# A change to a kernel

A Trainium2 kernel in raw Bass. Each change is traced through the code before it is run; then its result is given, and at the end why.

## The kernel

This version passes the check below. Parts that the changes do not touch are left out, as marked.

~~~python
import math
from contextlib import ExitStack
import numpy as np
import concourse.bass as bass
from concourse import mybir
P = 128
ALU = mybir.AluOpType
ACT = mybir.ActivationFunctionType
F32 = mybir.dt.float32
FR = mybir.dt.float32r
BF16 = mybir.dt.bfloat16
I32 = mybir.dt.int32
U32 = mybir.dt.uint32
AX_X = mybir.AxisListType.X
MAGIC = 1.5 * 2.0 ** 23
EPS = 1e-5
class Turn:
    def __init__(self, i, c, u=2):
        self.i, self.c, self.u = i, c, u
    def plus(self, d):
        return Turn(self.i, self.c + d, self.u)
    def times(self, m, d=0):
        return self.i * (self.u * m) + (self.c * m + d)
    @property
    def n(self):
        return self.times(1)
    def slot(self, ring):
        return self.c % ring
    def round(self, ring):
        return self.i * (self.u // ring) + self.c // ring
    @property
    def par(self):
        return self.slot(2)
    @property
    def half(self):
        return self.round(2)
    def n_from(self, first):
        return not isinstance(self.i, int) or self.n >= first
    def within(self, end):
        return not isinstance(self.i, int) or 0 <= self.n < end
def xattn_ffn_kernel(nc, x, ctx_in, pos, Wq, Wkv, Wout, bout, Wg, W1, W2, W3, out):
    B, N, D = x.shape
    CD = ctx_in.shape[2]
    E, H, _ = W1.shape
    TOKENS = B * N
    T = TOKENS // P
    KC = D // P
    HEADS, HD = 32, 8
    RG = 4
    GH = 4
    GW = GH * HD
    TR = 4
    SCALE = float(np.float32(1.0) / np.sqrt(np.float32(HD)))
    H2 = 64
    HP = P + H2
    RC = TOKENS + P
    NBLK = 2 * TOKENS // P + E - 1
    SPARE = E - 1
    NPAIR = T + 6
    RW = D + 1
    NOWHERE = 1 << 20
# ... lines 62 to 66 left out
    routed = nc.dram_tensor("routed_rows", (E * RC + SPARE * P, RW), F32, kind="Internal").ap()
    results = nc.dram_tensor("result_rows", (2 * TOKENS, D), F32, kind="Internal").ap()
    with ExitStack() as es:
        def sb(name, shape, dt=F32):
            return es.enter_context(nc.sbuf_tensor(name, shape, dt))
        def sem(name):
            return es.enter_context(nc.semaphore(name))
        ps_s = es.enter_context(nc.psum_tensor("logit_banks", [P, RG * 512], F32))
        ps_qkv = es.enter_context(nc.psum_tensor("qkv_banks", [P, 1024], F32))
        ps_nd = es.enter_context(nc.psum_tensor("bank6", [P, 512], F32))
        ps_tr = es.enter_context(nc.psum_tensor("bank7", [P, 512], F32))
# ... lines 78 to 129 left out
        dest = sb("dest", [P, T, 2])
        pad_row = sb("pad_row", [P, RW])
        wq_raw = sb("wq_raw", [P, KC, D])
        wkv_raw = sb("wkv_raw", [P, 2 * D])
# ... lines 134 to 158 left out
        blk_row = sb("blk_row", [1, NBLK])
        cnt_i = sb("cnt_i", [1, E], I32)
        row_i = sb("row_i", [1, NBLK], I32)
        RB = 8
        xb = sb("xb", [P, RB, RW])
        act_h = sb("act_h", [P, 2, H])
        gated = sb("gated", [P, 2, HP + H2])
        kqT_third = sb("kqT_third", [P, 512])
        blk_dest = sb("blk_dest", [P, RB], I32)
        wdiff = sb("wdiff", [P, T])
        wexp = sb("wexp", [P, T])
        wsum = sb("wsum", [P, T])
        wtop = sb("wtop", [P, 2, T])
        with ExitStack() as attention:
            def early(name, shape):
                return attention.enter_context(nc.sbuf_tensor(name, shape, F32))
# ... lines 175 to 182 left out
        def kqT(t):
            return kqT_ring[t.slot(3)].rearrange("p (x n) -> p x n", x=4)
        ms = mid[:, 2048:3072]
        rope_b, rot = mid[:, 3072:3584], mid[:, 3584:4096]
        w12_lo = sb("w12_lo", [P, E, KC, 2 * H], FR)
        w3_lo = sb("w3_lo", [P, E, D], FR)
        x_hi = sb("x_hi", [P, 2, D], FR)
        x_lo = sb("x_lo", [P, 2, D], FR)
        h_hi = sb("h_hi", [P, 2, 2, P], FR)
        h_lo = sb("h_lo", [P, 2, 2, P], FR)
        wqk_in = sem("wqk_in")
        wqk_ready = sem("wqk_ready")
        pos_in = sem("pos_in")
        w_in = sem("w_in")
        wf1_in = sem("wf1_in")
        wf2_in = sem("wf2_in")
        wf3_in = sem("wf3_in")
        in_tile = [sem("in_even"), sem("in_odd")]
        pool_const = sem("pool_const")
        pool_step = sem("pool_step")
        dve_const = sem("dve_const")
        dve_step = sem("dve_step")
        rope_tables = sem("rope_tables")
        wt_done = sem("wt_done")
        waits_over = sem("waits_over")
        wt_hi = sem("wt_hi")
        wt_sb = sem("wt_sb")
        stats1_done, mv1_done, xn_done, xb_done = (sem(s) for s in ("stats1_done", "mv1_done", "xn_done", "xb_done"))
        eps_done, rstd_done, negmean_done, bias_done, std_done = (
            sem(s) for s in ("eps_done", "rstd_done", "negmean_done", "bias_done", "std_done"))
        xT_done, xT_sb, qk_done, v_done, v_sb = (sem(s) for s in ("xT_done", "xT_sb", "qk_done", "v_done", "v_sb"))
        rope_done, rot_done = sem("rope_done"), sem("rot_done")
        kqT_done, kqT_sb, km_done, qm_done = (sem(s) for s in ("kqT_done", "kqT_sb", "km_done", "qm_done"))
        s_done, max_done, mT_done, mT_sb, ms_in, st_done, exp_done, pv_done = (
            sem(s) for s in ("s_done", "max_done", "mT_done", "mT_sb", "ms_in", "st_done", "exp_done", "pv_done"))
        gate_x_done, gate_done = sem("gate_x_done"), sem("gate_done")
        wg_in, wg_centred, wout_T, wout_T_sb, bout_T, bout_T_sb, gate_w, gate_w_sb = (
            sem(s) for s in ("wg_in", "wg_centred", "wout_T", "wout_T_sb", "bout_T", "bout_T_sb", "gate_w", "gate_w_sb"))
        rden_done, norm_done, out_done, x1_done = (sem(s) for s in ("rden_done", "norm_done", "out_done", "x1_done"))
        stats2_done, mv2_done = sem("stats2_done"), sem("mv2_done")
        x2c_done = sem("x2c_done")
        top_done, rank_done, rank_read, slot_done = (
            sem(s) for s in ("top_done", "rank_done", "rank_read", "slot_done"))
        route_step = sem("route_step")
        chosen_done = sem("chosen_done")
        scattered = [sem(f"scattered{n}") for n in range(TR)]
        spare_in = sem("spare_in")
        cnt_done, cnt_i_done, tab_step, row_done, pad_in, pad2_in = (
            sem(s) for s in ("cnt_done", "cnt_i_done", "tab_step", "row_done", "pad_in", "pad2_in"))
        blk_in = [sem(f"blk_in{n}") for n in range(RB)]
        bT_hi, hT_hi = sem("bT_hi"), sem("hT_hi")
        bT_done, bT_sb, h_done, silu_done, gated_done, hT_done, hT_sb, y_done, y_copied = (
            sem(s) for s in ("bT_done", "bT_sb", "h_done", "silu_done", "gated_done", "hT_done", "hT_sb",
                             "y_done", "y_copied"))
        y_out = [sem(f"y_out{n}") for n in range(RB)]
        dest_done = sem("dest_done")
        wdiff_done, wexp_done, wtop_done = sem("wdiff_done"), sem("wexp_done"), sem("wtop_done")
        wg_done, wg_sb = sem("wg_done"), sem("wg_sb")
        y_back = [sem(f"y_back{n}") for n in range(4)]
        half_done, o_done = sem("half_done"), sem("o_done")
        o_stored = [sem(f"o_stored{n}") for n in range(4)]
        N_POOL_CONST, N_DVE_CONST, N_W = 9, 11, 2
        NWT = 2 * E * KC + E
        SLOT_BANKS = (0, 4, 4, 0, 4, 4, 0, 0, 4, 4, 0, 0)
        NWA = sum(SLOT_BANKS)
        NWB = NWT - 10
        wt_banks = [banks[0], banks[1], banks[2], banks[3]]
        ps_h, ps_y, ps_hT = banks[0:2], banks[2:4], banks[4:6]
        woutT, boutT = late[:, 0:512], late[:, 512:768]
        y_sb = w12a[:, 0:RB, :]
        y_in = mid[:].rearrange("p (v k a d) -> p v k a d", v=4, k=2, a=2)
        o_sb = late[:, 0:2048].rearrange("p (v a d) -> p v a d", v=4, a=2)
        y_half = rope_a[:].rearrange("p (a d) -> p a d", a=2)
        def weight_bank(n):
            if n < E * KC:
                return 1, n // KC, n % KC
            if n < E * KC + E:
                return 3, n - E * KC, 0
            n -= E * KC + E
            return 2, n // KC, n % KC
        def weight_copy(n):
            kind, e, c = weight_bank(n)
            ps = wt_banks[n % 4]
            if kind == 3:
                rest = w3_hi[H2:P, e, 1, :]
                return (w3_hi[:, e].rearrange("p c d -> p (c d)"), ps[:, 0:2 * D],
                        [(w3_lo[:, e], ps[:, 0:D], w3_hi[:, e, 0, :]), (rest, ps[H2:P, D:2 * D], rest)])
            first = 0 if kind == 1 else H
            hi = w12_hi[:, e, c, first:first + H]
            return hi, ps[:, 0:H], [(w12_lo[:, e, c, first:first + H], ps[:, 0:H], hi)]
        def is_first(t, ahead):
            return isinstance(t.i, int) and t.c == -ahead
        def unrolled(t):
            return isinstance(t.i, int)
        def banks_of(t, slot):
            if not isinstance(t.i, int) or t.c < T:
                return range(0)
            k = (t.c - T) * 4 + slot
            return range(sum(SLOT_BANKS[:k]), sum(SLOT_BANKS[:k + 1]))
        block = es.enter_context(nc.Block())
        def apart(eng):
            eng.sem_inc(waits_over, 1)
        def wait_past(eng, semaphore, value):
            if not (isinstance(value, int) and value <= 0):
                eng.wait_ge(semaphore, value)
        def pipeline(body):
            def do(stage, t, *args):
                if t.within(T):
                    stage(t, *args)
            for c in range(-6, T + 4):
                body(do, Turn(0, c, TR))
        def blocks(eng, body, after, prepare=None):
            def do(stage, b):
                if b.within(NBLK):
                    stage(b)
            for c in range(NBLK + after):
                if prepare and c > RB and c < NBLK and (c - 2) % RB == 0:
                    prepare(c - 2)
                body(do, Turn(0, c, RB))
        def pad_experts(eng, first, padded):
            eng.wait_ge(cnt_i_done, 1)
            counts = [eng.alloc_register(f"count{first + n}") for n in range(E // 2)]
            eng.load(counts, cnt_i[0:1, first:first + E // 2])
            for n, reg in enumerate(counts):
                rows = eng.snap(reg, min_val=0, max_val=TOKENS)
                eng.dma_start(routed[bass.ds(rows + (first + n) * RC, P), :], pad_row[:]).then_inc(padded, 16)
        def last_weights(do_banks, stage, prepare=lambda: None):
            do_banks(range(NWA, NWA + 4))
            prepare()
            do_banks(range(NWA + 4, NWB))
            stage(Turn(0, 0, RB))
            do_banks(range(NWB, NWB + 4))
            stage(Turn(0, 1, RB))
            do_banks(range(NWB + 4, NWT))
        def upto(value):
            return min(value, T) if isinstance(value, int) else value
        def upto2(value):
            return min(value, 2 * T) if isinstance(value, int) else value
        @block.sync
        def _(sp):
            def load_tile(t):
                wait_past(sp, xb_done, t.n - 1)
                wait_past(sp, xT_done, t.n - 1)
                sp.dma_start(x_sb[:, t.par, :], x_rows[bass.ds(t.times(P), P), :]).then_inc(in_tile[t.par], 16)
                sp.dma_start(ctx_sb[:, t.par, :], ctx_rows[bass.ds(t.times(P), P), :]).then_inc(in_tile[t.par], 16)
            load_tile(Turn(0, 0, TR))
            sp.dma_start(wg_raw[:], Wg).then_inc(wg_in, 16)
            sp.dma_start(wq_raw[:], Wq.rearrange("(c p) n -> p c n", p=P)).then_inc(wqk_in, 16)
            sp.dma_start(wkv_raw[:], Wkv).then_inc(wqk_in, 16)
            sp.dma_start(pos_sb[:], pos_rows).then_inc(pos_in, 16)
            load_tile(Turn(0, 1, TR))
            sp.dma_start(bout_sb[:], bout.rearrange("(a n) -> a n", a=1).broadcast_to([P, D])).then_inc(w_in, 16)
            sp.dma_start(wout_sb[:, :, 0:D], Wout.rearrange("(c p) n -> p c n", p=P)).then_inc(w_in, 16)
            def load_ffn(c):
                if c == 2:
                    sp.dma_start(w12a[:], W1[:, 0:P, :].rearrange("e h d -> h e d")).then_inc(wf1_in, 16)
                if c == 4:
                    sp.dma_start(w12b[:], W1[:, P:H, :].rearrange("e h d -> h e d")).then_inc(wf1_in, 16)
                if c in (6, 8):
                    k = (c - 6) // 2
                    sp.dma_start(w3_raw[:, k, :, 0:H], W3[:, k * P:(k + 1) * P, :].rearrange("e p h -> p e h"))\
                        .then_inc(wf3_in, 16)
                    sp.dma_start(w3_raw[:, k, :, HP:HP + H - P],
                                 W3[:, k * P:(k + 1) * P, P:H].rearrange("e p h -> p e h")).then_inc(wf3_in, 16)
                if 10 <= c < 10 + SPARE:
                    r0 = E * RC + (c - 10) * P
                    sp.dma_start(routed[r0:r0 + P, :], pad_row[:]).then_inc(spare_in, 16)
            def send_max(t):
                sp.wait_ge(mT_sb, t.n + 1)
                wait_past(sp, st_done, t.times(2))
                for r in range(RG):
                    sp.dma_start(ms[32 * r:32 * r + 1, :].rearrange("a (g n) -> a g n", n=P),
                                 mT[8 * r:8 * r + 8, t.par, :]).then_inc(ms_in, 16)
            def body(do, t):
                do(send_max, t.plus(1))
                if t.n_from(-4):
                    do(load_tile, t.plus(6))
                if t.c == 2:
                    sp.wait_ge(pool_const, N_POOL_CONST)
                load_ffn(t.c)
            pipeline(body)
            sp.wait_ge(wt_done, E * KC)
            sp.dma_start(w12a[:], W2[:, 0:P, :].rearrange("e h d -> h e d")).then_inc(wf2_in, 16)
            sp.dma_start(w12b[:], W2[:, P:H, :].rearrange("e h d -> h e d")).then_inc(wf2_in, 16)
            pad_experts(sp, 0, pad_in)
            sp.wait_ge(row_done, 1)
            sp.wait_ge(pad_in, 16 * (E // 2))
            sp.wait_ge(pad2_in, 16 * (E // 2))
            sp.wait_ge(spare_in, 16 * SPARE)
            for par in range(TR):
                sp.wait_ge(scattered[par], 32 * (T // TR))
            def load_block(b):
                wait_past(sp, bT_done, b.n - RB + 1)
                apart(sp)
                wait_past(sp, dest_done, b.n - RB + 1)
                apart(sp)
                row = sp.value_load(row_i[0:1, bass.ds(b.n, 1)], min_val=0, max_val=E * RC + (SPARE - 1) * P)
                sp.dma_start(xb[:, b.slot(RB), :], routed[bass.ds(row, P), :]).then_inc(blk_in[b.slot(RB)], 16)
            blocks(sp, lambda do, b: do(load_block, b), 0)
            for n in range(RB):
                sp.wait_ge(y_out[n], 16 * ((NBLK - n + RB - 1) // RB))
            back = results.rearrange("(k r) d -> k r d", k=2)
            def load_results(i, u):
                for k in range(2):
                    r0 = i * (8 * P) + u * 2 * P
                    sp.dma_start(y_in[:, u, k], back[k, bass.ds(r0, 2 * P), :].rearrange("(a p) d -> p a d", p=P))\
                        .then_inc(y_back[u], 16)
            for u in range(4):
                load_results(0, u)
            with sp.Fori(1, T // 8) as i:
                for u in range(4):
                    sp.wait_ge(o_done, i * 8 + (2 * u - 6))
                    apart(sp)
                    load_results(i, u)
        @block.gpsimd
        def _(pool):
            nc.gpsimd.memset(minus_half[:], -0.5).then_inc(pool_const, 1)
            nc.gpsimd.memset(ident[:], 0.0).then_inc(pool_step, 1)
            nc.gpsimd.memset(mask32[:], 1.0).then_inc(pool_step, 1)
            nc.gpsimd.memset(tri[:], 1.0).then_inc(pool_step, 1)
            nc.gpsimd.memset(pad_row[:], 0.0).then_inc(pool_step, 1)
            pool.wait_ge(pool_step, 4)
            nc.gpsimd.affine_select(out=ident[:], in_=ident[:], compare_op=ALU.not_equal, fill=1.0, base=0,
                                    pattern=[[-1, P]], channel_multiplier=1).then_inc(pool_const, 1)
            nc.gpsimd.affine_select(out=mask32[:], in_=mask32[:], compare_op=ALU.is_ge, fill=0.0, base=0,
                                    pattern=[[-4, 32]], channel_multiplier=1).then_inc(pool_step, 1)
            pool.wait_ge(pool_step, 5)
            nc.gpsimd.affine_select(out=mask32[:], in_=mask32[:], compare_op=ALU.is_ge, fill=0.0, base=3,
                                    pattern=[[4, 32]], channel_multiplier=-1).then_inc(pool_const, 1)
            nc.gpsimd.affine_select(out=tri[:], in_=tri[:], compare_op=ALU.is_gt, fill=0.0, base=0,
                                    pattern=[[1, P]], channel_multiplier=-1).then_inc(pool_const, 1)
            nc.gpsimd.iota(dest_i[:], [[P, T], [TOKENS, 2]], base=0, channel_multiplier=1).then_inc(pool_const, 1)
            nc.gpsimd.iota(iota_ei[:], [[1, E]], base=0, channel_multiplier=0).then_inc(pool_const, 1)
            nc.gpsimd.iota(jrow_i[:], [[1, NBLK]], base=0, channel_multiplier=0).then_inc(pool_const, 1)
            nc.gpsimd.memset(pad_row[:, D:RW], float(NOWHERE)).then_inc(pool_const, 1)
            nc.gpsimd.memset(onesrow[:], 1.0).then_inc(pool_const, 1)
            def pair(t):
# ... lines 420 to 440 left out
            def normalise_x(t):
                pool.wait_ge(negmean_done, t.n + 1)
                wait_past(pool, xT_done, t.n - 1)
                nc.gpsimd.tensor_scalar(xn[:, t.par, :], x_sb[:, t.par, :], negmean[:, t.n, 0:1],
                                        rstd[:, t.n, 0:1], ALU.add, ALU.mult).then_inc(xn_done, 1)
            def add_bias(t):
                pool.wait_ge(w_in, 16 * N_W)
                nc.gpsimd.tensor_tensor(xres[:, bass.ds(t.n, 1), :].rearrange("p a d -> p (a d)"),
                                        x_sb[:, t.par, :], bout_sb[:], ALU.add).then_inc(xb_done, 1)
            def mask_keys(t):
# ... lines 451 to 457 left out
            def scatter(t):
                pool.wait_ge(slot_done, t.n + 1)
                pool.wait_ge(x2c_done, t.n + 1)
                for k in range(2):
                    nc.gpsimd.indirect_dma_start(
                        routed[:, :], bass.IndirectOffsetOnAxis(ap=slots[:, t.slot(TR), k:k + 1], axis=0),
                        xs[:, t.slot(TR), k, :], None).then_inc(scattered[t.slot(TR)], 16)
            def rotate(t):
                pool.wait_ge(rope_done, t.n + 1)
                wait_past(pool, kqT_done, t.n)
                nc.gpsimd.tensor_tensor(rot[:], rope_a[:], rope_b[:], ALU.add).then_inc(rot_done, 1)
            pool.wait_ge(dve_const, N_DVE_CONST)
            def body(do, t):
                do(rotate, t.plus(2))
                if t.plus(4).within(T) or t.plus(-2).within(T):
                    pair(t)
                do(normalise_x, t.plus(4))
                do(mask_keys, t.plus(2))
                do(scatter, t.plus(-3))
                do(add_bias, t.plus(4))
            pipeline(body)
            def take_dest(b):
                pool.wait_ge(blk_in[b.slot(RB)], b.round(RB) * 16 + 16)
                wait_past(pool, y_out[b.slot(RB)], b.round(RB) * 16)
                apart(pool)
                nc.gpsimd.tensor_copy(blk_dest[:, b.slot(RB):b.slot(RB) + 1], xb[:, b.slot(RB), D:RW])\
                    .then_inc(dest_done, 1)
            def store_block(b):
# ... lines 486 to 488 left out
                nc.gpsimd.indirect_dma_start(
                    results[:, :], bass.IndirectOffsetOnAxis(ap=blk_dest[:, b.slot(RB):b.slot(RB) + 1], axis=0),
                    y_sb[:, b.slot(RB), :], None, bounds_check=2 * TOKENS - 1, oob_is_err=False)\
                    .then_inc(y_out[b.slot(RB)], 16)
            def ffn_body(do, b):
                do(take_dest, b)
                do(store_block, b.plus(-2))
            blocks(pool, ffn_body, 2)
        @block.vector
        def _(dve):
            V = nc.vector
            def stats_of_x(t):
                dve.wait_ge(in_tile[t.par], t.half * 32 + 32)
                wait_past(dve, mv1_done, t.n)
                V.bn_stats(stats[:, 0, :], x_sb[:, t.par, :]).then_inc(stats1_done, 1)
            def mean_of_x(t):
                dve.wait_ge(stats1_done, t.n + 1)
                V.bn_aggr(mv[:, t.n, 0, :], stats[:, 0, :]).then_inc(mv1_done, 1)
# ... lines 507 to 526 left out
            def keep_gate(t):
                dve.wait_ge(std_done, t.n + 1)
                dve.wait_ge(gate_w_sb, 2)
                V.scalar_tensor_tensor(gate_x[:, t.slot(TR + 1), :], ps_a, std1[:, t.n:t.n + 1], gate_b[:],
                                       ALU.mult, ALU.add).then_inc(gate_x_done, 1)
            def peak(t):
                dve.wait_ge(s_done, t.n + 1)
                for half in range(2):
                    V.tensor_reduce(negmax[:, t.par, 16 * half:16 * half + 16],
                                    ps_s[:, 1024 * half:1024 * half + 1024].rearrange("p (h k) -> p h k", k=N),
                                    AX_X, ALU.max, negate=True).then_inc(max_done, 1)
            def invert_sums(t):
                dve.wait_ge(pv_done, t.times(2, 2))
                wait_past(dve, norm_done, t.n)
                V.reciprocal(rden[:], ps_nd[:, D:2 * D]).then_inc(rden_done, 1)
            def normalise_attn(t):
                dve.wait_ge(rden_done, t.n + 1)
                wait_past(dve, out_done, t.n)
                V.tensor_tensor(attnT[:], ps_nd[:, 0:D], rden[:], ALU.mult).then_inc(norm_done, 1)
            def row(t):
                return xres[:, bass.ds(t.n, 1), :].rearrange("p a d -> p (a d)")
            def residual(t):
                dve.wait_ge(out_done, t.n + 1)
                dve.wait_ge(xb_done, t.n + 1)
                V.tensor_tensor(row(t), ps_nd[:, 0:D], row(t), ALU.add).then_inc(x1_done, 1)
            def scores(t):
                dve.wait_ge(gate_x_done, t.n + 1)
                V.tensor_tensor(gate_s[:], ps_nd[:, D:D + E], gate_x[:, t.slot(TR + 1), :], ALU.add)\
                    .then_inc(gate_done, 1)
            def stats_of_x1(t):
                dve.wait_ge(x1_done, t.n + 1)
                wait_past(dve, mv2_done, t.n)
                V.bn_stats(stats[:, 1, :], row(t)).then_inc(stats2_done, 1)
            def mean_of_x1(t):
                dve.wait_ge(stats2_done, t.n + 1)
                V.bn_aggr(mv[:, t.n + 6, 1, :], stats[:, 1, :]).then_inc(mv2_done, 1)
            def best_scores(t):
                dve.wait_ge(gate_done, t.n + 1)
                wait_past(dve, slot_done, t.n)
                V.max(top8[:, t.n, :], gate_s[:]).then_inc(route_step, 1)
            def best_experts(t):
                dve.wait_ge(route_step, t.times(4, 1))
                V.max_index(idx8[:], top8[:, t.n, :], gate_s[:]).then_inc(route_step, 1)
            def mark_choices(t):
                dve.wait_ge(route_step, t.times(4, 2))
                V.tensor_tensor(onehot[:], iota_e[:].unsqueeze(1).broadcast_to([P, 2, E]),
                                idx8[:, 0:2].unsqueeze(2).broadcast_to([P, 2, E]), ALU.is_equal).then_inc(route_step, 1)
            def join_choices(t):
                dve.wait_ge(route_step, t.times(4, 3))
                wait_past(dve, rank_done, t.n)
                V.tensor_tensor(chosen[:], onehot[:, 0, :], onehot[:, 1, :], ALU.add).then_inc(top_done, 1)
            def place_tokens(t):
                dve.wait_ge(rank_done, t.n + 1)
                wait_past(dve, chosen_done, t.n)
                V.tensor_tensor(place[:], ps_rank, region[:], ALU.add).then_inc(rank_read, 1)
                V.tensor_tensor(seen[:], seen[:], chosen[:], ALU.add).then_inc(chosen_done, 1)
            def select_places(t):
                dve.wait_ge(rank_read, t.n + 1)
                V.tensor_tensor(place2[:], onehot[:], place[:].unsqueeze(1).broadcast_to([P, 2, E]), ALU.mult)\
                    .then_inc(route_step, 1)
            def set_slots(t):
                dve.wait_ge(route_step, t.times(4, 4))
                wait_past(dve, scattered[t.slot(TR)], t.round(TR) * 32)
                with nc.allow_low_precision(reason="sums of one row number and zeros"):
                    V.tensor_reduce(slots[:, t.slot(TR), :], place2[:], AX_X, ALU.add).then_inc(slot_done, 1)
            steps = [0]
            def step(ins):
                steps[0] += 1
                ins.then_inc(dve_step, 1)
                dve.wait_ge(dve_step, steps[0])
# ... lines 597 to 611 left out
            step(V.tensor_copy(iota_e[:], iota_ei[:]))
            V.tensor_scalar(region[:], iota_e[:], float(RC), None, ALU.mult).then_inc(dve_const, 1)
            V.tensor_copy(jrow[:], jrow_i[:]).then_inc(dve_const, 1)
            V.tensor_copy(dest[:], dest_i[:]).then_inc(dve_const, 1)
            def prepare():
                dve.wait_ge(wg_in, 16)
                step(V.tensor_reduce(wg_sum[:], wg_raw[:], AX_X, ALU.add))
                step(V.tensor_scalar(wg_mean[:], wg_sum[:], -1.0 / D, None, ALU.mult))
                V.tensor_scalar(wg_c[:], wg_raw[:], wg_mean[:, 0:1], None, ALU.add).then_inc(wg_centred, 1)
                dve.wait_ge(wqk_in, 32)
                def by_head(into, raw):
                    for c in range(2):
                        for i in range(2):
                            ins = V.tensor_copy(
                                into.rearrange("p (c r i x m) -> p c r i x m", c=2, r=RG, i=2, m=4)[:, c, :, i]
                                .rearrange("p r (y z) m -> p r y z m", y=2),
                                raw.rearrange("p (r y c z m i) -> p r y c z m i", r=RG, y=2, c=2, z=2, i=2)[
                                    :, :, :, c, :, :, i])
                    ins.then_inc(wqk_ready, 1)
                for c in range(KC):
                    by_head(wq_p[:, c, 0:D], wq_raw[:, c])
                by_head(wk_p[:], wkv_raw[:, 0:D])
                V.tensor_copy(wv_p[:].rearrange("p c (y x) -> p y c x", x=2 * HD),
                              wkv_raw[:, D:2 * D].rearrange("p (y c x) -> p y c x", c=2, x=2 * HD))\
                    .then_inc(wqk_ready, 1)
                dve.wait_ge(pos_in, 16)
                step(V.tensor_copy(ang[:, 0, :, :, 0], pos_sb[:]))
                step(V.tensor_scalar(ang[:, 0, :, :, 1], pos_sb[:], 10000.0 ** -0.5, None, ALU.mult))
                step(V.tensor_scalar(ang[:, 1], ang[:, 0], math.pi / 2, None, ALU.add))
                af = ang[:].rearrange("p a t c h -> p (a t c h)")
                step(V.tensor_scalar(turns[:], af, 1 / (2 * math.pi), MAGIC, ALU.mult, ALU.add))
                step(V.tensor_scalar(turns[:], turns[:], MAGIC, None, ALU.subtract))
                step(V.scalar_tensor_tensor(af, turns[:], -6.28125, af, ALU.mult, ALU.add))
                step(V.scalar_tensor_tensor(af, turns[:], -(2 * math.pi - 6.28125), af, ALU.mult, ALU.add))
                V.tensor_scalar(af, af, 3.1415925, -3.1415925, ALU.min, ALU.max).then_inc(rope_tables, 1)
            def weights(t, slot):
                split_weights(banks_of(t, slot))
            def split_weights(which):
                for n in which:
                    if n == 0:
                        dve.wait_ge(pv_done, 2 * T)
                    dve.wait_ge(wt_hi, n + 1)
                    for lo, ps, hi in weight_copy(n)[2]:
                        ins = V.tensor_tensor(lo, ps, hi.bitcast(F32), ALU.subtract)
                    ins.then_inc(wt_sb, 1)
            def body(do, t):
                do(residual, t.plus(-2))
                do(scores, t.plus(-2))
                do(stats_of_x1, t.plus(-2))
                do(rope, t.plus(2))
                do(mean_of_x1, t.plus(-2))
                do(keep_gate, t.plus(2))
                do(peak, t.plus(1))
                do(best_scores, t.plus(-2))
                do(best_experts, t.plus(-2))
                do(mark_choices, t.plus(-2))
                do(join_choices, t.plus(-2))
                weights(t, 0)
                do(invert_sums, t.plus(-1))
                do(normalise_attn, t.plus(-1))
                do(place_tokens, t.plus(-2))
                do(select_places, t.plus(-2))
                weights(t, 1)
                do(set_slots, t.plus(-2))
                do(stats_of_x, t.plus(5))
                do(mean_of_x, t.plus(5))
                if is_first(t, 5):
                    prepare()
                weights(t, 2)
                weights(t, 3)
            pipeline(body)
            dve.wait_ge(cnt_done, 1)
            dve.wait_ge(wt_done, E * KC + E)
            tabs = [0]
            def tab(ins):
                tabs[0] += 1
                ins.then_inc(tab_step, 1)
                dve.wait_ge(tab_step, tabs[0])
            tab(V.tensor_copy(cntf[:], ps_k[0:1, 0:E]))
            V.tensor_copy(cnt_i[:], cntf[:]).then_inc(cnt_i_done, 1)
            tab(V.tensor_scalar(nblk[:], cntf[:], 1.0 / P, (P - 1) / P - 0.5 + 0.5 / P, ALU.mult, ALU.add))
            tab(V.tensor_scalar(nblk[:], nblk[:], MAGIC, None, ALU.add))
            tab(V.tensor_scalar(nblk2[:], nblk[:], MAGIC, None, ALU.subtract))
            V.tensor_scalar(skip[:], nblk2[:], -float(P), float(RC), ALU.mult, ALU.add)
            tab(V.tensor_tensor_scan(blk_end[:], onesrow[:], nblk2[:], 0.0, ALU.mult, ALU.add))
            je = [1, NBLK, E]
            tab(V.tensor_tensor(ended, jrow[:].unsqueeze(2).broadcast_to(je),
                                blk_end[:].unsqueeze(1).broadcast_to(je), ALU.is_ge))
            tab(V.tensor_tensor(ended_n, ended, skip[:].unsqueeze(1).broadcast_to(je), ALU.mult))
            tab(V.tensor_reduce(blk_first[:], ended_n, AX_X, ALU.add))
            tab(V.scalar_tensor_tensor(blk_row[:], jrow[:], float(P), blk_first[:], ALU.mult, ALU.add))
            V.tensor_copy(row_i[:], blk_row[:]).then_inc(row_done, 1)
            tab(V.tensor_reduce(blk_exp[:], ended, AX_X, ALU.add))
            tab(V.tensor_scalar(exp_i[:], blk_exp[:], float(E - 1), None, ALU.min))
            tab(V.tensor_tensor(wdiff[:], top8[:, :, 1], top8[:, :, 0], ALU.subtract))
            V.tensor_tensor(wdiff[:], wdiff[:], rstd[:, 6:6 + T, 1], ALU.mult).then_inc(wdiff_done, 1)
            def gate(b):
                dve.wait_ge(silu_done, b.n + 1)
                wait_past(dve, hT_done, b.n - 1)
                V.tensor_tensor(gated[:, b.par, 0:H], act_h[:, b.par, :], ps_h[b.par][:, H:2 * H], ALU.mult)
                V.tensor_tensor(gated[:, b.par, HP:HP + H - P], act_h[:, b.par, P:H], ps_h[b.par][:, H + P:2 * H],
                                ALU.mult).then_inc(gated_done, 1)
            def split_hT(b):
                dve.wait_ge(hT_hi, b.n + 1)
                V.tensor_tensor(h_lo[:, b.par].rearrange("p c t -> p (c t)"), ps_hT[b.par][:, 0:2 * P],
                                h_hi[:, b.par].rearrange("p c t -> p (c t)").bitcast(F32), ALU.subtract).then_inc(hT_sb, 1)
            def split_xbT(b):
                dve.wait_ge(bT_hi, b.n + 1)
                V.tensor_tensor(x_lo[:, b.par, :], ps_tr[:, 0:D], x_hi[:, b.par, :].bitcast(F32), ALU.subtract).then_inc(bT_sb, 1)
            def ffn_body(do, b):
                do(gate, b)
                do(split_hT, b.plus(-1))
                do(split_xbT, b.plus(2))
            last_weights(split_weights, split_xbT)
            dve.wait_ge(wexp_done, 1)
            V.tensor_scalar(wsum[:], wexp[:], 1.0, None, ALU.add).then_inc(wtop_done, 1)
            dve.wait_ge(wtop_done, 1)
            V.reciprocal(wtop[:, 0, :], wsum[:]).then_inc(wtop_done, 1)
            dve.wait_ge(wtop_done, 2)
            V.tensor_tensor(wtop[:, 1, :], wexp[:], wtop[:, 0, :], ALU.mult).then_inc(wtop_done, 1)
            blocks(dve, ffn_body, 1)
            def combine(i, u):
                dve.wait_ge(y_back[u], i * 32 + 32)
                wait_past(dve, o_done, i * 8 + 2 * u)
                for a in range(2):
                    t = i * 8 + (2 * u + a)
                    V.scalar_tensor_tensor(y_half[:, a], y_in[:, u, 0, a], wtop[:, 0, bass.ds(t, 1)],
                                           xres[:, bass.ds(t, 1), :].rearrange("p a d -> p (a d)"),
                                           ALU.mult, ALU.add).then_inc(half_done, 1)
                wait_past(dve, o_stored[u], i * 16)
                for a in range(2):
                    t = i * 8 + (2 * u + a)
                    dve.wait_ge(half_done, t + 1)
                    V.scalar_tensor_tensor(o_sb[:, u, a], y_in[:, u, 1, a], wtop[:, 1, bass.ds(t, 1)], y_half[:, a],
                                           ALU.mult, ALU.add).then_inc(o_done, 1)
            for u in range(4):
                combine(0, u)
            with dve.Fori(1, T // 8) as i:
                for u in range(4):
                    combine(i, u)
        @block.scalar
        def _(act):
            S = nc.scalar
            def copy_xT(t):
                act.wait_ge(xT_done, t.n + 1)
                wait_past(act, v_done, t.n - TR + 1)
                S.activation(xT[:, t.slot(TR)], ps_tr[:, 0:3 * P], ACT.Copy).then_inc(xT_sb, 1)
            def copy_v(t):
                act.wait_ge(v_done, t.n + 1)
                wait_past(act, pv_done, t.times(2, -2))
                for c in range(2):
                    into = vst[64 * c:64 * c + 64, t.par].rearrange("p (j q) c -> p j q c", q=2)
                    for q in range(2):
                        ins = S.activation(into[:, :, q, 16 * c + 8 * q:16 * c + 8 * q + 8],
                                           ps_v[64 * c:64 * c + 64, :].rearrange(
                                               "p (j q d) -> p j q d", q=2, d=HD)[:, :, q], ACT.Copy)
                ins.then_inc(v_sb, 1)
            def copy_kqT(t):
                act.wait_ge(kqT_done, t.n + 1)
                wait_past(act, st_done, t.times(2, -4))
                S.activation(kqT_ring[t.slot(3)], ps_tr[:], ACT.Copy).then_inc(kqT_sb, 1)
# ... lines 773 to 780 left out
            def copy_mT(t):
                act.wait_ge(mT_done, t.n + 1)
                wait_past(act, ms_in, t.times(16 * RG, -16 * RG))
                S.activation(mT[:, t.par, :], ps_mT, ACT.Copy).then_inc(mT_sb, 1)
            def exponential(t, half):
                act.wait_ge(st_done, t.times(2, half + 1))
                wait_past(act, pv_done, t.times(2, half - 1))
                S.activation(pT[:, 1024 * half:1024 * half + 1024], ps_s[:, 1024 * half:1024 * half + 1024], ACT.Exp,
                             scale=SCALE).then_inc(exp_done, 1)
            def normalise_x1(t):
                act.wait_ge(bias_done, t.n + 1)
                wait_past(act, scattered[t.slot(TR)], t.round(TR) * 32)
                row = xres[:, bass.ds(t.n, 1), :].rearrange("p a d -> p (a d)")
                for k in range(2):
                    S.activation(xs[:, t.slot(TR), k, 0:D], row, ACT.Identity, bias=bias[:, t.n + 6, 1:2],
                                 scale=rstd[:, t.n + 6, 1:2])
                S.activation(xs[:, t.slot(TR), :, D:RW],
                             dest[:, bass.ds(t.n, 1), :].rearrange("p a k -> p (a k)").unsqueeze(2), ACT.Copy)\
                    .then_inc(x2c_done, 1)
            def weights(t, slot):
                copy_weights(banks_of(t, slot))
            def copy_weights(which):
                for n in which:
                    act.wait_ge(wt_done, n + 1)
                    hi, ps, _ = weight_copy(n)
                    S.activation(hi, ps, ACT.Copy).then_inc(wt_hi, 1)
            def sines():
                act.wait_ge(rope_tables, 1)
                af = ang[:].rearrange("p a t c h -> p a t (c h)")
                S.activation(sin_t[:, :, 0, :], af[:, 0], ACT.Sin, scale=-1.0).then_inc(rope_tables, 1)
                S.activation(sin_t[:, :, 1, :], af[:, 0], ACT.Sin).then_inc(rope_tables, 1)
                S.activation(cos_t[:], af[:, 1], ACT.Sin).then_inc(rope_tables, 1)
            def copy_wg():
                act.wait_ge(wg_done, 1)
                S.activation(wq_p[:, :, D:D + E], ps_nd[:, 0:KC * E].rearrange("p (c e) -> p c e", c=KC), ACT.Copy)\
                    .then_inc(wg_sb, 1)
            def copy_gate_weights():
                act.wait_ge(wout_T, 1)
                S.activation(woutT, ps_nd[:], ACT.Copy).then_inc(wout_T_sb, 1)
                act.wait_ge(bout_T, 1)
                S.activation(boutT, ps_nd[:, 0:D], ACT.Copy).then_inc(bout_T_sb, 1)
                act.wait_ge(gate_w, 1)
                S.activation(wout_sb[:, :, D:D + E], ps_nd[:, D:D + 2 * E].rearrange("p (c e) -> p c e", c=KC), ACT.Copy)\
                    .then_inc(gate_w_sb, 1)
                S.activation(gate_b[:], ps_nd[:, D + 2 * E:D + 3 * E], ACT.Copy).then_inc(gate_w_sb, 1)
            act.wait_ge(dve_const, N_DVE_CONST)
            def body(do, t):
                if is_first(t, 4):
                    copy_wg()
                if is_first(t, 3):
                    copy_gate_weights()
                do(mask_queries, t.plus(1))
                do(copy_kqT, t.plus(2))
                do(copy_mT, t.plus(1))
                do(normalise_x1, t.plus(-2))
                weights(t, 0)
                do(exponential, t, 0)
                do(exponential, t, 1)
                do(copy_v, t.plus(1))
                weights(t, 1)
                do(copy_xT, t.plus(4))
                if is_first(t, 4):
                    sines()
                weights(t, 2)
                weights(t, 3)
            pipeline(body)
            pad_experts(act, E // 2, pad2_in)
            def copy_xbT(b):
                act.wait_ge(bT_done, b.n + 1)
                wait_past(act, h_done, b.n - 1)
                S.activation(x_hi[:, b.par, :], ps_tr[:, 0:D], ACT.Copy).then_inc(bT_hi, 1)
            def copy_hT(b):
                act.wait_ge(hT_done, b.n + 1)
                wait_past(act, y_done, b.n - 1)
                S.activation(h_hi[:, b.par].rearrange("p c t -> p (c t)"), ps_hT[b.par][:, 0:2 * P], ACT.Copy)\
                    .then_inc(hT_hi, 1)
            def copy_y(b):
                act.wait_ge(y_done, b.n + 1)
                wait_past(act, y_out[b.slot(RB)], b.round(RB) * 16)
                S.activation(y_sb[:, b.slot(RB), :], ps_y[b.par][:, 0:D], ACT.Copy).then_inc(y_copied, 1)
            def silu(b):
                act.wait_ge(h_done, b.n + 1)
                wait_past(act, gated_done, b.n - 1)
                S.activation(act_h[:, b.par, :], ps_h[b.par][:, 0:H], ACT.Silu).then_inc(silu_done, 1)
            def ffn_body(do, b):
                do(silu, b)
                do(copy_hT, b.plus(-1))
                do(copy_xbT, b.plus(2))
                do(copy_y, b.plus(-2))
            last_weights(copy_weights, copy_xbT)
            act.wait_ge(wdiff_done, 1)
            S.activation(wexp[:], wdiff[:], ACT.Exp).then_inc(wexp_done, 1)
            blocks(act, ffn_body, 2)
            with act.Fori(0, T // 8) as i:
                for u in range(4):
                    act.wait_ge(o_done, i * 8 + (2 * u + 2))
                    act.dma_start(out_rows[bass.ds(i * (8 * P) + u * 2 * P, 2 * P), :].rearrange(
                        "(a p) d -> p a d", p=P), o_sb[:, u]).then_inc(o_stored[u], 16)
            for u in range(4):
                act.wait_ge(o_stored[u], 16 * (T // 8))
        @block.tensor
        def _(pe):
            M = nc.tensor
            def transpose_x(t):
                pe.wait_ge(xn_done, t.n + 1)
                pe.wait_ge(in_tile[t.par], t.half * 32 + 32)
                wait_past(pe, xT_sb, t.n)
                wait_past(pe, kqT_sb, t.n - 1)
                for c in range(KC):
                    M.transpose(ps_tr[:, c * P:(c + 1) * P], xn[:, t.par, c * P:(c + 1) * P], ident[:])
                M.transpose(ps_tr[:, D:D + P], ctx_sb[:, t.par, :], ident[:]).then_inc(xT_done, 1)
            def project_k(t):
                pe.wait_ge(xT_sb, t.n + 1)
                wait_past(pe, rope_done, t.n)
                wait_past(pe, v_sb, t.n - 2)
                M.matmul(ps_k, xT[:, t.slot(TR), D:D + P], wk_p[:], start=True, stop=True)
# ... lines 897 to 922 left out
            def logits(t):
                pe.wait_ge(km_done, t.times(KC, KC))
                wait_past(pe, exp_done, t.times(2, -2))
                for b in range(2):
                    for c in range(KC):
                        for r in range(RG):
                            rows = slice(32 * r, 32 * r + 32)
                            ins = M.matmul(banks[r][64 * c:64 * c + 64, b * D:(b + 1) * D],
                                           kqT(t)[rows, c, 64 * b:64 * b + 64],
                                           km[rows, c, b].rearrange("p h k -> p (h k)"), start=True, stop=True)
                ins.then_inc(s_done, 1)
            def transpose_max(t):
                pe.wait_ge(max_done, t.times(2, 2))
                wait_past(pe, mT_sb, t.n)
                M.transpose(ps_mT, negmax[:, t.par, :], ident[:]).then_inc(mT_done, 1)
            def shifted_logits(t):
                pe.wait_ge(qm_done, t.n + 1)
                pe.wait_ge(max_done, upto2(t.times(2, 4)))
                for b in range(2):
                    for c in range(KC):
                        for r in range(RG):
                            rows = slice(32 * r, 32 * r + 32)
                            M.matmul(banks[r][64 * c:64 * c + 64, b * D:(b + 1) * D],
                                     kqT(t)[rows, KC + c, 64 * b:64 * b + 64],
                                     qm[rows, t.par, c, b].rearrange("p h k -> p (h k)"),
                                     start=(b == 0), stop=False, skip_group_check=True)
                pe.wait_ge(ms_in, t.times(16 * RG, 16 * RG))
# ... lines 950 to 992 left out
            def weights(t, slot):
                transpose_weights(banks_of(t, slot))
# ... lines 995 to 1016 left out
            def transpose_wg():
                pe.wait_ge(wg_centred, 1)
                for c in range(KC):
                    ins = M.transpose(ps_nd[:, c * E:(c + 1) * E], wg_c[:, c * P:(c + 1) * P], ident[0:E, 0:E])
                ins.then_inc(wg_done, 1)
# ... lines 1022 to 1043 left out
            def body(do, t):
                if is_first(t, 4):
                    transpose_wg()
                if is_first(t, 3):
                    pe.wait_ge(wqk_ready, KC + 2)
                do(logits, t.plus(1))
                do(attend, t.plus(-1), 0)
                do(attend, t.plus(-1), 1)
                weights(t, 0)
                do(transpose_kq, t.plus(2))
                do(transpose_max, t.plus(1))
                do(shifted_logits, t)
                do(rank, t.plus(-2))
                weights(t, 1)
                do(project_k, t.plus(3))
                do(project_v, t.plus(1))
                do(project_out, t.plus(-1))
                do(project_q, t.plus(3))
                if is_first(t, 3):
                    make_gate_weights()
                weights(t, 2)
                do(transpose_x, t.plus(4))
                weights(t, 3)
            pipeline(body)
            pe.wait_ge(chosen_done, T)
            pe.wait_ge(x1_done, T)
            M.matmul(ps_k[:, 0:E], ones_bf[:], seen[:], start=True, stop=True).then_inc(cnt_done, 1)
            def transpose_block(b):
                pe.wait_ge(blk_in[b.slot(RB)], b.round(RB) * 16 + 16)
                wait_past(pe, bT_sb, b.n)
                for c in range(KC):
                    ins = M.transpose(ps_tr[:, c * P:(c + 1) * P], xb[:, b.slot(RB), c * P:(c + 1) * P], ident[:])
                ins.then_inc(bT_done, 1)
            ahead = [pe.alloc_register(f"expert{n}") for n in range(RB + 2)]
            experts, first_known = [], [0]
            def load_experts(first):
                count = min(RB + 2, NBLK - first) if isinstance(first, int) else RB + 2
                pe.load(ahead[:count], exp_i[0:1, bass.ds(first, count)])
                first_known[0] = first if isinstance(first, int) else 0
                experts[:] = [pe.snap(r, min_val=0, max_val=E - 1) for r in ahead[:count]]
            def expert_of(b):
                return experts[b.c - first_known[0]]
            def hidden(b):
                e = expert_of(b)
                pe.wait_ge(bT_sb, b.n + 1)
                wait_past(pe, gated_done, b.n - 1)
                parts = [(x, w, c) for c in range(KC) for x, w in ((x_hi, w12_hi), (x_hi, w12_lo), (x_lo, w12_hi))]
                for n, (x, w, c) in enumerate(parts):
                    ins = M.matmul(ps_h[b.par][:, 0:2 * H], x[:, b.par, c * P:(c + 1) * P],
                                   w[:, bass.ds(e, 1), c, :].rearrange("p a h -> p (a h)"),
                                   start=(n == 0), stop=(n == len(parts) - 1))
                ins.then_inc(h_done, 1)
            def transpose_hidden(b):
                pe.wait_ge(gated_done, b.n + 1)
                wait_past(pe, hT_sb, b.n - 1)
                M.transpose(ps_hT[b.par][:, 0:P], gated[:, b.par, 0:P], ident[:])
                M.transpose(ps_hT[b.par][:, P:2 * P], gated[:, b.par, P:HP + H2], ident[:]).then_inc(hT_done, 1)
            def result(b):
                e = expert_of(b)
                pe.wait_ge(hT_sb, b.n + 1)
                wait_past(pe, y_copied, b.n - 1)
                main, rest = w3_hi[:, bass.ds(e, 1), 0, :], w3_hi[:, bass.ds(e, 1), 1, :]
                parts = [(h_hi, 0, main), (h_hi, 0, w3_lo[:, bass.ds(e, 1), :]), (h_hi, 1, rest),
                         (h_lo, 0, main), (h_lo, 1, rest)]
                for n, (h, c, w) in enumerate(parts):
                    ins = M.matmul(ps_y[b.par][:, 0:D], h[:, b.par, c, :], w.rearrange("p a d -> p (a d)"),
                                   start=(n == 0), stop=(n == len(parts) - 1))
                ins.then_inc(y_done, 1)
            def first_experts():
                pe.wait_ge(wdiff_done, 1)
                load_experts(0)
            last_weights(transpose_weights, transpose_block, first_experts)
            pe.wait_ge(wt_sb, NWT)
            def ffn_body(do, b):
                do(hidden, b)
                do(transpose_hidden, b.plus(-1))
                do(transpose_block, b.plus(2))
                do(result, b.plus(-2))
            blocks(pe, ffn_body, 2, load_experts)
    return nc
_INS = ['x', 'ctx_1024', 'fside_BxSx2_0', 'L0_xattn_Wq', 'L0_xattn_Wkv', 'L0_xattn_Wout', 'L0_xattn_bout',
        'L0_ffn_Wg', 'L0_ffn_W1', 'L0_ffn_W2', 'L0_ffn_W3']
def kernel(**inputs):
    import numpy as _np
    import concourse.bacc as _bacc
    from concourse import mybir as _mybir
    from concourse.bass_utils import run_bass_kernel_spmd as _run
    nc = _bacc.Bacc("TRN2", target_bir_lowering=False, num_devices=1)
    arrays, args = {}, []
    for name in _INS:
        a = _np.ascontiguousarray(inputs[name])
        arrays[f"in_{name}_dram"] = a
        args.append(nc.dram_tensor(f"in_{name}_dram", a.shape, _mybir.dt.from_np(a.dtype), kind="ExternalInput").ap())
    args.append(nc.dram_tensor("out_0_dram", (64, 64, 256), _mybir.dt.float32, kind="ExternalOutput").ap())
    xattn_ffn_kernel(nc, *args)
    r = _run(nc, [arrays], core_ids=[0])
    return r.results[0]["out_0_dram"]
~~~

## The check

Each version is built for the chip and then run in the instruction-level simulator with its race detector on. The run must end, and the outputs must be finite and agree with the reference within bounds. A version can fail by a data race, a semaphore race, a deadlock, NaN or inf, wrong values, a read of memory that it has not written, or a refusal by the build. The simulator fills memory that was never written with NaN and refuses most reads of bytes that still belong to an earlier tile.

## Change 1, to the kernel above

~~~diff
--- before.py
+++ after.py
@@ -227,8 +227,8 @@
         chosen_done = sem("chosen_done")
         scattered = [sem(f"scattered{n}") for n in range(TR)]
         spare_in = sem("spare_in")
-        cnt_done, cnt_i_done, tab_step, row_done, pad_in, pad2_in = (
-            sem(s) for s in ("cnt_done", "cnt_i_done", "tab_step", "row_done", "pad_in", "pad2_in"))
+        cnt_done, cnt_i_done, tab_step, row_done, pad_in = (
+            sem(s) for s in ("cnt_done", "cnt_i_done", "tab_step", "row_done", "pad_in"))
         blk_in = [sem(f"blk_in{n}") for n in range(RB)]
         bT_hi, hT_hi = sem("bT_hi"), sem("hT_hi")
         bT_done, bT_sb, h_done, silu_done, gated_done, hT_done, hT_sb, y_done, y_copied = (
@@ -299,13 +299,13 @@
                 if prepare and c > RB and c < NBLK and (c - 2) % RB == 0:
                     prepare(c - 2)
                 body(do, Turn(0, c, RB))
-        def pad_experts(eng, first, padded):
+        def pad_experts(eng, padded):
             eng.wait_ge(cnt_i_done, 1)
-            counts = [eng.alloc_register(f"count{first + n}") for n in range(E // 2)]
-            eng.load(counts, cnt_i[0:1, first:first + E // 2])
+            counts = [eng.alloc_register(f"count{n}") for n in range(E)]
+            eng.load(counts, cnt_i[0:1, 0:E])
             for n, reg in enumerate(counts):
                 rows = eng.snap(reg, min_val=0, max_val=TOKENS)
-                eng.dma_start(routed[bass.ds(rows + (first + n) * RC, P), :], pad_row[:]).then_inc(padded, 16)
+                eng.dma_start(routed[bass.ds(rows + n * RC, P), :], pad_row[:]).then_inc(padded, 16)
         def last_weights(do_banks, stage, prepare=lambda: None):
             do_banks(range(NWA, NWA + 4))
             prepare()
@@ -364,10 +364,9 @@
             sp.wait_ge(wt_done, E * KC)
             sp.dma_start(w12a[:], W2[:, 0:P, :].rearrange("e h d -> h e d")).then_inc(wf2_in, 16)
             sp.dma_start(w12b[:], W2[:, P:H, :].rearrange("e h d -> h e d")).then_inc(wf2_in, 16)
-            pad_experts(sp, 0, pad_in)
+            pad_experts(sp, pad_in)
             sp.wait_ge(row_done, 1)
-            sp.wait_ge(pad_in, 16 * (E // 2))
-            sp.wait_ge(pad2_in, 16 * (E // 2))
+            sp.wait_ge(pad_in, 16 * E)
             sp.wait_ge(spare_in, 16 * SPARE)
             for par in range(TR):
                 sp.wait_ge(scattered[par], 32 * (T // TR))
@@ -694,13 +693,18 @@
             tab(V.tensor_scalar(nblk2[:], nblk[:], MAGIC, None, ALU.subtract))
             V.tensor_scalar(skip[:], nblk2[:], -float(P), float(RC), ALU.mult, ALU.add)
             tab(V.tensor_tensor_scan(blk_end[:], onesrow[:], nblk2[:], 0.0, ALU.mult, ALU.add))
+            split_weights(range(NWA, NWA + 1))
             je = [1, NBLK, E]
             tab(V.tensor_tensor(ended, jrow[:].unsqueeze(2).broadcast_to(je),
                                 blk_end[:].unsqueeze(1).broadcast_to(je), ALU.is_ge))
+            split_weights(range(NWA + 1, NWA + 2))
             tab(V.tensor_tensor(ended_n, ended, skip[:].unsqueeze(1).broadcast_to(je), ALU.mult))
+            split_weights(range(NWA + 2, NWA + 3))
             tab(V.tensor_reduce(blk_first[:], ended_n, AX_X, ALU.add))
+            split_weights(range(NWA + 3, NWA + 4))
             tab(V.scalar_tensor_tensor(blk_row[:], jrow[:], float(P), blk_first[:], ALU.mult, ALU.add))
             V.tensor_copy(row_i[:], blk_row[:]).then_inc(row_done, 1)
+            split_weights(range(NWA + 4, NWA + 5))
             tab(V.tensor_reduce(blk_exp[:], ended, AX_X, ALU.add))
             tab(V.tensor_scalar(exp_i[:], blk_exp[:], float(E - 1), None, ALU.min))
             tab(V.tensor_tensor(wdiff[:], top8[:, :, 1], top8[:, :, 0], ALU.subtract))
@@ -722,7 +726,11 @@
                 do(gate, b)
                 do(split_hT, b.plus(-1))
                 do(split_xbT, b.plus(2))
-            last_weights(split_weights, split_xbT)
+            split_weights(range(NWA + 5, NWB))
+            split_xbT(Turn(0, 0, RB))
+            split_weights(range(NWB, NWB + 4))
+            split_xbT(Turn(0, 1, RB))
+            split_weights(range(NWB + 4, NWT))
             dve.wait_ge(wexp_done, 1)
             V.tensor_scalar(wsum[:], wexp[:], 1.0, None, ALU.add).then_inc(wtop_done, 1)
             dve.wait_ge(wtop_done, 1)
@@ -844,7 +852,6 @@
                 weights(t, 2)
                 weights(t, 3)
             pipeline(body)
-            pad_experts(act, E // 2, pad2_in)
             def copy_xbT(b):
                 act.wait_ge(bT_done, b.n + 1)
                 wait_past(act, h_done, b.n - 1)
~~~

### Trace

1. The diff, hunk by hunk.
 - Semaphores: `pad2_in` leaves the tuple and its name list; six names become five on both sides.
 - `pad_experts(eng, padded)`: E registers `count0..`, one load of `cnt_i[0:1, 0:E]`, and E DMAs from `pad_row` into `routed` at `rows + n * RC`.
 - SP: calls `pad_experts(sp, pad_in)`, waits `pad_in >= 16 * E`, drops the wait on `pad2_in`.
 - DVE table code: five `split_weights` calls of one bank each, NWA to NWA+4, between the `tab` steps. They touch `wt_hi`, `wt_sb`, PSUM banks 0-3 and the `_lo` weights.
 - DVE after `ffn_body`: `last_weights(split_weights, split_xbT)` is written out, beginning at NWA+5.
 - ACT: `pad_experts(act, E // 2, pad2_in)` is removed.

2. Constants. `SLOT_BANKS` sums to 4+4+4+4+4+4 = 24, so NWA = 24. The output shape gives D = 256, hence KC = 2. The DVE line `dve.wait_ge(wt_done, E * KC + E)` asks for 3E, and NWT = 2*E*KC + E = 5E. E comes from `W1.shape`, which is not printed. With E = 8, 3E = 24 equals NWA, NWT = 40 and NWB = 30. The step that matters below needs only NWB > NWA + 4, since the bank numbers are written relative to NWA.

3. Pad DMAs. Is any padding lost with the ACT call gone? Before, SP covered experts 0..E/2-1 and ACT covered E/2..E-1, each at base `(first + n) * RC`. Now n runs 0..E-1 with base `n * RC`: for n = 0 the rows start at `rows`, for n = 4 at `rows + 4*RC`, for n = 7 at `rows + 7*RC`. The set of destinations is the same. The last one ends at or below 7*RC + TOKENS + P = 8*RC, inside `routed`.

4. Pad semaphore. Each DMA adds 16 to `pad_in`, so E DMAs give 16*E, the value SP waits for. The wait wants the total of all of them, so DMAs that finish out of order cannot meet it early; this agrees with the Trainium skill's DMA page, which says that only the full increments show that the data has landed. Every printed use of `pad2_in` went: the declaration, the ACT call and the SP wait. The ordering with `cnt_i` is still `eng.wait_ge(cnt_i_done, 1)`, and `cnt_i_done` is incremented by the `tensor_copy` before any inserted call. Closed.

5. Coverage of banks on DVE. The inserted calls take 24, 25, 26, 27, 28; then `range(NWA + 5, NWB)` takes 29, `split_xbT` for block 0, 30..33, `split_xbT` for block 1, then 34..39. Each bank is split once and in ascending order, so `wt_sb` still ends at NWT = 40. The counts are right; the remaining matter is whether each wait can be met where it now stands.

6. What does the first inserted call wait for? `split_weights(range(24, 25))` runs `dve.wait_ge(wt_hi, 25)`. ACT raises `wt_hi` in `copy_weights`, after `act.wait_ge(wt_done, 25)`. ACT reaches `last_weights(copy_weights, copy_xbT)` directly after its pipeline, now without a pad call in front. `wt_done` comes from PE's `transpose_weights` (body partly left out), called first in `last_weights` with `range(NWA, NWA + 4)`. PE gets there after its `chosen_done`, `x1_done` and count matmul, none of which depend on the table code. W2 must be in place: SP issues those loads after `wt_done >= E * KC`, long before this. Calls 24 to 27 can be met.

7. Fifth inserted call, bank 28. It stands after `V.tensor_copy(row_i[:], blk_row[:]).then_inc(row_done, 1)`, and before `tab(V.tensor_reduce(blk_exp[:], ...))`. It runs `dve.wait_ge(wt_hi, 29)`. On ACT, bank 28 is the first of the second `do_banks` of `last_weights`: `act.wait_ge(wt_done, 29)`. ACT's `prepare` is the default lambda and does nothing, so ACT stands on `wt_done`.

8. Who transposes bank 28? On PE, `last_weights(transpose_weights, transpose_block, first_experts)` runs `do_banks(range(NWA, NWA + 4))`, that is 24..27, then `prepare()`, and only then `do_banks(range(NWA + 4, NWB))`, that is 28, 29. `prepare` is `first_experts`, whose first line is `pe.wait_ge(wdiff_done, 1)`.

9. Who raises `wdiff_done`? The only printed increment is on DVE: `V.tensor_tensor(wdiff[:], wdiff[:], rstd[:, 6:6 + T, 1], ALU.mult).then_inc(wdiff_done, 1)`. It follows the `blk_exp`, `exp_i` and `wdiff` steps, all after the bank 28 call. The cycle: DVE waits for `wt_hi` 29 before issuing the wdiff product; ACT waits for `wt_done` 29 before copying bank 28; PE waits for `wdiff_done` 1 before transposing bank 28.

10. Can any of the three slip past? Could another caller supply the counts? `banks_of` in the pipeline ends at sum(SLOT_BANKS) = 24, so banks 24 and up come only through `last_weights`. One `wt_done` per bank is what ACT's own `n + 1` and the waits `E * KC` and `E * KC + E` presume, so 28 is its value at `first_experts`. Could PE's reorder window help? The skill's TensorE page allows only LDWEIGHTS to be pulled ahead, with matmuls in program order; a wait for a semaphore that is never raised is not passed. The wait on DVE likewise sits in that engine's own stream, ahead of the wdiff instructions. Nothing else feeds it.

11. The same test on bank 27, to see where the boundary lies: `wt_hi` 28 needs `wt_done` 28, which PE gives before `prepare`. In the old order all of `last_weights` stood after the wdiff product, so PE's wait was met without any split.

12. Other effects. Splits between `tab` steps write `w12_lo` and leave `tab_step` counts untouched. Where `ended` and `ended_n` live is in lines left out, so any overlap with the split's banks is not judged. No new operand form appears: the splits are the existing calls moved.

13. Weighing. The pad merge closes on its counts, and banks 24-27 are supported by PE before its wait. Bank 28 closes a three-engine cycle, DVE to ACT to PE to DVE, on every schedule. The forecast is that the run stops there, with `wt_done` at 28 and `wdiff_done` at 0, before the expert blocks start.

Verdict before the run: it deadlocks (chance of passing: 3 in 100).

### Result

The version deadlocked.

~~~text
DeadlockException: Deadlock detected!
simulate(): machine quiescent with 29 timeline(s) still parked — deadlock:
  core 0 I-12892: parked on SemWait { wait: SyncWait { sync_type: semaphore, id: 207, ant_name: Some("wdiff_done"), wait_mode: sem_ge_imm, wait_value: Some(1), wait_reg: None }, receive_overhead_ns: 12 }
  core 0 I-2836: parked on SemWait { wait: SyncWait { sync_type: semaphore, id: 197, ant_name: Some("y_copied"), wait_mode: sem_ge_imm, wait_value: Some(1), wait_reg: None }, receive_overhead_ns: 8 }
  core 0 I-5389: parked on SemWait { wait: SyncWait { sync_type: semaphore, id: 116, ant_name: Some("wt_hi"), wait_mode: sem_ge_imm, wait_value: Some(29), wait_reg: None }, receive_overhead_ns: 7 }
[cut]
~~~

## Trying a fix

Steps 7 to 9 name this cycle: the message shows `wt_hi` awaited at 29 (DVE, bank 28) and `wdiff_done` at 1 (PE's `first_experts`); the rest is cut. Bank 28's split must follow the `wdiff` product; the later split range can take it, with PE's order unchanged.

~~~diff
--- before.py
+++ after.py
@@ -705,5 +705,4 @@
             tab(V.scalar_tensor_tensor(blk_row[:], jrow[:], float(P), blk_first[:], ALU.mult, ALU.add))
             V.tensor_copy(row_i[:], blk_row[:]).then_inc(row_done, 1)
-            split_weights(range(NWA + 4, NWA + 5))
             tab(V.tensor_reduce(blk_exp[:], ended, AX_X, ALU.add))
             tab(V.tensor_scalar(exp_i[:], blk_exp[:], float(E - 1), None, ALU.min))
@@ -727,5 +726,5 @@
                 do(split_hT, b.plus(-1))
                 do(split_xbT, b.plus(2))
-            split_weights(range(NWA + 5, NWB))
+            split_weights(range(NWA + 4, NWB))
             split_xbT(Turn(0, 0, RB))
             split_weights(range(NWB, NWB + 4))
~~~

DVE now raises `wdiff_done` before it waits for `wt_hi` 29, so PE can pass `first_experts` and transpose bank 28. Banks 24 to 27 stay between the table steps and 28 onward follow once each, so `wt_sb` still ends at NWT. The remaining risk is an overlap of `ended` or `ended_n` with what the moved splits write, or an ordering that ACT's removed wait on `cnt_i_done` supplied; the printed waits make both unlikely. Chance of passing: 90 in 100.

The patched version passed the check.

With the cycle gone, this check found no other fault in the patched version; the patched version was not run on a chip. The patch cures the cycle and adds no wait. It gives up one of the change's five early splits: bank 28 returns behind the `wdiff` product, while 24 to 27 and the pad merge stay. The place of `prepare` on PE could be mended instead.

## Why change 1 failed

The rule comes from the code: a semaphore wait holds its engine's stream, so engines whose waits form a cycle all stop. Before the change, each DVE split from `NWA` on stood after the `wdiff` product, so PE's wait in `prepare` was met without any of them. A chip would hang too, since its engines wait on the same semaphores (not run).

The trace in hindsight. Steps 7 to 9 decided it, and they hold. Step 13's "before the expert blocks start" is wrong: `row_done` is raised before the bank 28 call, so SP can load the first blocks, and the awaited `y_copied` 1 in the message belongs to the block loops; PE, parked at `wdiff_done`, had not begun the expert matmuls. Step 2's E = 8 was assumed from an unprinted shape; NWA + 4 = 28 rests on `SLOT_BANKS` alone. Step 10's one `wt_done` per bank rests on `transpose_weights`, whose body is left out whole, not partly as step 6 says; the result agrees with it. Step 12 left the place of `ended` open: the patched version passed with four of the five splits still between the table steps, which says nothing of the fifth. The merge of the pads on SP, closed in steps 3 and 4, also stands in the patched version.

To carry over. When work that waits is moved ahead of a semaphore increment on one engine, follow each moved wait through the engines that supply it and check that none of them waits for that same increment first, including inside a callback such as `prepare`.
